# A change to a kernel

A Trainium2 kernel in raw Bass. Each change is traced through the code before it is run; then its result is given, and at the end why.

## The inputs

The reference program's inputs, by name, type and shape:

~~~text
L0_attn_x: float32 [2, 2048, 128]
L0_attn_W_in: float32 [512, 128]
L0_attn_conv_w: float32 [256, 1, 4]
L0_attn_conv_b: float32 [256]
L0_attn_W_x: float32 [96, 256]
L0_attn_W_dt: float32 [256, 64]
L0_attn_b_dt: float32 [256]
L0_attn_A_log: float32 [256, 16]
L0_attn_W_out: float32 [128, 256]
L0_ffn_Wg: float32 [8, 128, 512]
L0_ffn_Wu: float32 [8, 128, 512]
L0_ffn_Wd: float32 [8, 512, 128]
L0_c: float32 [2, 128]
L0_wmod: float32 [128, 768]
~~~

## The kernel

This version passes the check below. Parts that the changes do not touch are left out, as marked.

~~~python
from contextlib import ExitStack
import concourse.bass as bass
from concourse import mybir
F32 = mybir.dt.float32
F32R = mybir.dt.float32r
ALU = mybir.AluOpType
ACT = mybir.ActivationFunctionType
P = 128
B, S, H = 2, 2048, 128
D, N, R, K = 256, 16, 64, 4
NE, F = 8, 512
L = 512
NC = B * S // L
CB = S // L
HALVES = D // P
PAIRS = N // 2
UNITS = PAIRS * HALVES
TB = L // P
FB = F // P
NB = NE * FB
PARTS = 4
BLOCKS = NB // PARTS
SLOTS = 8
EPS = 1e-5
EXP_LN = "natural_log_exp_and_others"
MISC_PRE, MISC_POST = 6, 4
MISC = MISC_PRE + MISC_POST
def is_first(c):
    return isinstance(c, int) and c == 0
def build(nc, x, w_in, cols_in, w_x, w_dt, a_log, w_out, w_gu, w_d, c_t, w_mod, out, bc_dram):
    with ExitStack() as ctx:
        def sb(name, shape, dt=F32):
            return ctx.enter_context(nc.sbuf_tensor(name, shape, dt))
        def bank(name):
            return ctx.enter_context(nc.psum_tensor(name, [P, 512], F32))
        def sem(name):
            return ctx.enter_context(nc.semaphore(name))
        gu_hi = sb("gu_hi", [P, NE, 2, F], F32R)
        gu_lo = sb("gu_lo", [P, NE, 2, F], F32R)
        wd = sb("wd", [P, NB, H])
        w_in_sb = sb("w_in_sb", [P, 2 * D])
        w_x_sb = sb("w_x_sb", [P, HALVES, R + 2 * N])
        w_dt_sb = sb("w_dt_sb", [R, D])
        w_out_sb = sb("w_out_sb", [P, HALVES, H])
        w_out_ga = sb("w_out_ga", [P, B, HALVES, H])
        cols = sb("cols", [P, HALVES, K + 2])
        a_neg = sb("a_neg", [P, HALVES, N])
        ident = sb("ident", [P, P])
        c_sb = sb("c_sb", [P, B])
        sc = sb("sc", [P, B])
        sc_wide = sb("sc_wide", [P, B, P])
        mod_sb = sb("mod_sb", [P, B, 6])
        ga_row = sb("ga_row", [P, B, H])
        ga_sign = sb("ga_sign", [P, B, H])
        gb_sign = sb("gb_sign", [P, B])
        minus_half = sb("minus_half", [P, TB])
        tok_z = sb("tok_z", [P, 2, L])
        tok, tok2 = (tok_z[:, k].rearrange("p (t h) -> p t h", t=TB) for k in range(2))
        ln_in = sb("ln_in", [P, 2, TB, 6])
        ln_mv = sb("ln_mv", [P, 2, TB, 2])
        ln_ve = sb("ln_ve", [P, 2, TB])
        ln_rstd = sb("ln_rstd", [P, 2, TB])
        h1 = sb("h1", [P, L])
        xs_ext = sb("xs_ext", [P, K - 1 + L])
        halo = sb("halo", [P, CB + 1, HALVES, K - 1])
        xc = sb("xc", [P, HALVES, L])
        x_dbl = sb("x_dbl", [P, L])
        log_part = sb("log_part", [P, HALVES, L])
        delta = sb("delta", [P, HALVES, L])
        du = sb("du", [P, HALVES, L])
        ring = sb("ring", [P, SLOTS, 2, L])
# ... lines 72 to 75 left out
        gate = sb("gate", [P, HALVES, L])
        x1 = sb("x1", [P, 2, TB, H])
        h2 = sb("h2", [P, L])
        h2_hi = sb("h2_hi", [P, L], F32R)
        h2_lo = sb("h2_lo", [P, L], F32R)
        p_tile = sb("p_tile", [P, BLOCKS, L])
        f_t = xs_ext[:, 0:L]
        g_bank = [bank("g0"), bank("g1")]
        u_bank = [bank("u0"), bank("u1")]
        acc = bank("acc")
        dbu_bank = [bank("dbu0"), bank("dbu1")]
        misc = bank("misc")
        small_in, gu_in, wd_in = sem("small_in"), sem("gu_in"), sem("wd_in")
        dve_set, act_set, pe_set, pool_set = sem("dve_set"), sem("act_set"), sem("pe_set"), sem("pool_set")
# ... lines 90 to 98 left out
        h1_ready, xs_ready, halo_in, conv_step, conv_done, xc_ready = (
            sem("h1_ready"), sem("xs_ready"), sem("halo_in"), sem("conv_step"), sem("conv_done"), sem("xc_ready"))
        xdbl_ready, z_ready, sp_step, sp_ready, delta_ready, du_ready = (
            sem("xdbl_ready"), sem("z_ready"), sem("sp_step"), sem("sp_ready"), sem("delta_ready"), sem("du_ready"))
        exp_done, dbu_done, scan_step, scan_done, pool_step, unit_reduced = (
            sem("exp_done"), sem("dbu_done"), sem("scan_step"), sem("scan_done"), sem("pool_step"), sem("unit_reduced"))
        gate_ready, r_ready, x1_ready, h2_full, h2_step, h2_ready = (
            sem("gate_ready"), sem("r_ready"), sem("x1_ready"), sem("h2_full"), sem("h2_step"), sem("h2_ready"))
# ... lines 107 to 109 left out
        def chunk_rows(t, c):
            return t[bass.ts(c, P), :]
        def misc_pre(i, k):
            return k if isinstance(i, int) and i < 0 else MISC_PRE + MISC * i + 2 + k
        def misc_post(i, k):
            last = 0 if isinstance(i, int) and i == NC - 1 else MISC_PRE
            return MISC_PRE + MISC * i + k + (last if k >= 2 else 0)
        block = ctx.enter_context(nc.Block())
        @block.sync
        def _(sp):
            def load_x(c):
                if not is_first(c):
                    sp.wait_ge(delta_ready, HALVES * c)
                sp.dma_start(tok_z[:, 0], chunk_rows(x, c)).then_inc(x_loaded, 16)
            def load_residual(c, stored):
                if stored is not None:
                    sp.wait_ge(out_stored, stored)
                sp.dma_start(x1[:, c % 2].rearrange("p t h -> p (t h)"), chunk_rows(x, c)).then_inc(xres_loaded, 16)
            def store_bc(c):
                sp.wait_ge(xdbl_ready, c + 1)
                sp.dma_start(bc_dram[bass.ts(c, 2 * N), :], x_dbl[R:R + 2 * N, :]).then_inc(bc_stored, 16)
            def load_pair(c, j):
                if j == 0:
                    sp.wait_ge(bc_stored, 16 * (c + 1))
                    sp.sem_inc(bc_seen, 1)
                def rows(first):
                    return bc_dram[bass.ds(2 * N * c + first + 2 * j, 2), :].partition_broadcast(P)
                if not (is_first(c) and j < 2):
                    sp.wait_ge(dbu_done, 2 * N * c + 4 * (j - 1))
                sp.dma_start(b_tile[:, j % 2], rows(0)).then_inc(b_loaded[j % 2], 16)
                if not (is_first(c) and j < 4):
                    sp.wait_ge(unit_reduced, UNITS * c + 2 * (j - 3))
                sp.dma_start(c_tile[:, j % 4], rows(N)).then_inc(c_loaded[j % 4], 16)
            def store_out(c):
                sp.wait_ge(out_ready, c + 1)
                sp.dma_start(chunk_rows(out, c), x1[:, c % 2].rearrange("p t h -> p (t h)")).then_inc(out_stored, 16)
            load_x(0)
            for dst, src in ((c_sb, c_t), (w_in_sb, w_in), (cols, cols_in), (w_x_sb, w_x), (w_dt_sb, w_dt),
                             (a_neg, a_log), (w_out_sb, w_out)):
                sp.dma_start(dst[:], src).then_inc(small_in, 16)
            sp.dma_start(b_tile[:].rearrange("p a b l -> p (a b l)")[:, 0:6 * H], w_mod).then_inc(small_in, 16)
            for e in range(NE):
                sp.dma_start(ring[:, e], w_gu[:, e]).then_inc(gu_in, 16)
                sp.wait_ge(gu_in, 16 * (e + 1))
            load_residual(0, None)
            sp.dma_start(wd[:], w_d).then_inc(wd_in, 16)
            store_bc(0)
            sp.wait_ge(pe_set, 2)
            load_pair(0, 0)
            load_pair(0, 1)
            def body(i, pre=True, late=True):
                if pre:
                    load_x(i + 1)
                load_pair(i, 2)
                load_pair(i, 3)
                if late:
                    store_out(i - 2)
                    load_residual(i, 16 * (i - 1))
                load_pair(i, 4)
                load_pair(i, 5)
                if pre:
                    store_bc(i + 1)
                load_pair(i, 6)
                load_pair(i, 7)
                if pre:
                    load_pair(i + 1, 0)
                    load_pair(i + 1, 1)
# ... lines 177 to 183 left out
            store_out(NC - 1)
            sp.wait_ge(out_stored, 16 * NC)
            sp.wait_ge(bc_stored, 16 * NC)
        @block.tensor
        def _(pe):
            def use_misc(k):
                if not is_first(k):
                    pe.wait_ge(misc_drained, k)
            def turn(dst, src, s_done):
                for t in range(TB):
                    last = nc.tensor.transpose(dst(t), src(t), ident[:])
                last.then_inc(s_done, 1)
            def pre_turn(c, k):
                use_misc(k)
                pe.wait_ge(xn_ready[0], c + 1)
                turn(lambda t: misc[:, t * P:(t + 1) * P], lambda t: tok[:, t, :], misc_filled)
            def in_proj(c, k, block_):
                use_misc(k)
                pe.wait_ge(h1_ready, c + 1)
                nc.tensor.matmul(misc[:], w_in_sb[:, block_ * P:(block_ + 1) * P], h1[:], start=True,
                                 stop=True).then_inc(misc_filled, 1)
            def x_proj(c, k):
                use_misc(k)
                pe.wait_ge(xc_ready, 2 * c + 2)
                for hf in range(HALVES):
                    last = nc.tensor.matmul(misc[0:R + 2 * N, :], w_x_sb[:, hf, :], xc[:, hf, :],
                                            start=(hf == 0), stop=(hf == 1))
                last.then_inc(misc_filled, 1)
            def dt_proj(c, k, hf):
                use_misc(k)
                pe.wait_ge(xdbl_ready, c + 1)
                nc.tensor.matmul(misc[:], w_dt_sb[:, hf * P:(hf + 1) * P], x_dbl[0:R, :], start=True,
                                 stop=True).then_inc(misc_filled, 1)
            def out_proj(c, k):
                use_misc(k)
                pe.wait_ge(r_ready, 2 * c + 2)
                for t in range(TB):
                    for hf in range(HALVES):
                        r_t = gate[:, hf, :].rearrange("p (q t) -> p t q", t=TB)[:, t, :]
                        last = nc.tensor.matmul(misc[:, t * P:(t + 1) * P], r_t, w_out_ga[:, c // CB, hf, :],
                                                start=(hf == 0), stop=(hf == 1))
                last.then_inc(misc_filled, 1)
            def post_turn(c, k):
                use_misc(k)
                pe.wait_ge(xn_ready[1], c + 1)
                turn(lambda t: misc[:, t * P:(t + 1) * P], lambda t: tok2[:, t, :], misc_filled)
# ... lines 230 to 240 left out
            def down(c, b):
                pe.wait_ge(p_ready, NB * c + b + 1)
                last = nc.tensor.matmul(acc[:], wd[:, b, :], p_tile[:, b % BLOCKS, :], start=(b == 0),
                                        stop=(b == NB - 1))
                if b == NB - 1:
                    last.then_inc(acc_ready, 1)
            def ffn_tail(c):
                pe.wait_ge(ft_ready, c + 1)
                turn(lambda t: acc[:, t * P:(t + 1) * P],
                     lambda t: f_t.rearrange("p (q t) -> p t q", t=TB)[:, t, :], ft_turned)
            pe.wait_ge(small_in, 16 * 8)
            pe.wait_ge(act_set, 1)
            w_mod_sb = b_tile[:].rearrange("p a b l -> p (a b l)")[:, 0:6 * H]
# ... lines 254 to 256 left out
            last.then_inc(pe_set, 1)
            pe.wait_ge(dve_set, 4)
            for b in range(B):
                last = nc.tensor.matmul(u_bank[0][:, b * H:(b + 1) * H], sc_wide[:, b, :],
# ... lines 261 to 266 left out
            x_proj(0, 3)
            dt_proj(0, 4, 0)
            dt_proj(0, 5, 1)
            def body(i, pre=True, ffn=True):
                tasks = {}
                tasks[0, -1] = lambda: in_proj(i, misc_post(i, 0), 2)
                tasks[0, 1] = lambda: in_proj(i, misc_post(i, 1), 3)
                if pre:
                    tasks[0, 9] = lambda: pre_turn(i + 1, misc_pre(i, 0))
                    tasks[0, 11] = lambda: in_proj(i + 1, misc_pre(i, 1), 0)
                    tasks[0, 14] = lambda: in_proj(i + 1, misc_pre(i, 2), 1)
                    tasks[1, 3] = lambda: x_proj(i + 1, misc_pre(i, 3))
                    tasks[1, 6] = lambda: dt_proj(i + 1, misc_pre(i, 4), 0)
                    tasks[1, 8] = lambda: dt_proj(i + 1, misc_pre(i, 5), 1)
                tasks[3, 5] = lambda: out_proj(i, misc_post(i, 2))
                tasks[3, 15] = lambda: post_turn(i, misc_post(i, 3))
                for part in range(PARTS):
                    for k in range(-1, 2 * BLOCKS):
                        if ffn and k >= 0:
                            (gate_up if k < BLOCKS else down)(i - 1, part * BLOCKS + k % BLOCKS)
                        if (part, k) in tasks:
                            tasks[part, k]()
                if ffn:
                    ffn_tail(i - 1)
# ... lines 291 to 301 left out
        def _(act):
            def turned(c, k, which, dst, s_done):
                act.wait_ge(misc_filled, k + 1)
                b = c // CB
                nc.scalar.activation(dst[:].rearrange("p (q t) -> p t q", t=TB),
                                     misc[:].rearrange("p (t q) -> p t q", t=TB), ACT.Identity,
                                     scale=mod_sb[:, b, which + 1:which + 2],
                                     bias=mod_sb[:, b, which:which + 1]).then_inc(s_done, 1)
                act.wait_ge(s_done, c + 1)
                act.sem_inc(misc_drained, 1)
            def pre_h(c, k):
                turned(c, k, 0, h1, h1_ready)
            def post_h(c, k):
                if not is_first(c):
                    act.wait_ge(h2_ready, c)
                turned(c, k, 3, h2, h2_full)
            def take_xs(c, k, hf):
                act.wait_ge(misc_filled, k + 1)
                if not (is_first(c) and hf == 0):
                    act.wait_ge(conv_done, HALVES * c + hf)
                nc.scalar.activation(xs_ext[:, K - 1:], misc[:], ACT.Copy).then_inc(xs_ready, 1)
                act.wait_ge(xs_ready, HALVES * c + hf + 1)
                act.sem_inc(misc_drained, 1)
            def silu_xc(c, hf):
                act.wait_ge(conv_done, HALVES * c + hf + 1)
                nc.scalar.activation(xc[:, hf, :], xc[:, hf, :], ACT.Silu).then_inc(xc_ready, 1)
            def take_xdbl(c, k):
                act.wait_ge(misc_filled, k + 1)
                if not is_first(c):
                    act.wait_ge(bc_stored, 16 * c)
                nc.scalar.activation(x_dbl[0:R + 2 * N, :], misc[0:R + 2 * N, :], ACT.Copy).then_inc(xdbl_ready, 1)
                act.wait_ge(xdbl_ready, c + 1)
                act.sem_inc(misc_drained, 1)
            def take_z(c, k, hf):
                act.wait_ge(misc_filled, k + 1)
                bias = cols[:, hf, K + 1:K + 2]
                nc.scalar.activation(tok_z[:, hf, :], misc[:], ACT.Identity, bias=bias)
                if not is_first(c):
                    act.wait_ge(delta_ready, HALVES * c)
                nc.scalar.activation(log_part[:, hf, :], misc[:], ACT.Abs, bias=bias).then_inc(z_ready, 1)
                act.wait_ge(z_ready, HALVES * c + hf + 1)
                act.sem_inc(misc_drained, 1)
            def softplus(c):
                act.wait_ge(z_ready, HALVES * (c + 1))
                for hf in range(HALVES):
                    nc.scalar.activation(log_part[:, hf, :], log_part[:, hf, :], ACT.Exp, scale=-1.0).then_inc(sp_step, 1)
                for hf in range(HALVES):
                    act.wait_ge(sp_step, HALVES * c + hf + 1)
                    nc.scalar.activation(log_part[:, hf, :], log_part[:, hf, :], ACT.Ln, bias=1.0).then_inc(sp_ready, 1)
            def exps(c, j):
                for hf in range(HALVES):
                    u = HALVES * j + hf
                    act.wait_ge(delta_ready, HALVES * c + HALVES)
                    if is_first(c) and u < SLOTS:
                        act.wait_ge(lo_done, u + 1)
                    else:
                        act.wait_ge(unit_reduced, UNITS * c + u - SLOTS + 1)
                    for m in range(2):
                        n = 2 * j + m
                        last = nc.scalar.activation(ring[:, u % SLOTS, m, :], delta[:, hf, :], ACT.Exp,
                                                    scale=a_neg[:, hf, n:n + 1])
                    last.then_inc(exp_done, 1)
            def silu_gate(c, k, hf):
                act.wait_ge(misc_filled, k + 1)
                nc.scalar.activation(gate[:, hf, :], misc[:], ACT.Silu).then_inc(gate_ready, 1)
                act.wait_ge(gate_ready, HALVES * c + hf + 1)
                act.sem_inc(misc_drained, 1)
            def silu_g(c, b):
                act.wait_ge(g_ready, NB * c + b + 1)
                nc.scalar.activation(p_tile[:, b % BLOCKS, :], g_bank[b % 2][:], ACT.Silu).then_inc(silu_done, 1)
            def ffn_out(c):
                act.wait_ge(acc_ready, c + 1)
                nc.scalar.activation(f_t, acc[:], ACT.Identity, scale=mod_sb[:, c // CB, 5:6]).then_inc(ft_ready, 1)
            act.wait_ge(small_in, 16 * 8)
            nc.scalar.activation(sc[:], c_sb[:], ACT.Silu).then_inc(act_set, 1)
            nc.scalar.activation(a_neg[:], a_neg[:], ACT.Exp).then_inc(act_set, 1)
            act.wait_ge(act_set, 2)
            nc.scalar.activation(a_neg[:], a_neg[:], ACT.Copy, scale=-1.0).then_inc(act_set, 1)
            for e in range(NE):
                act.wait_ge(gu_in, 16 * (e + 1))
                nc.scalar.activation(gu_hi[:, e], ring[:, e], ACT.Copy).then_inc(hi_done, 1)
            act.wait_ge(dve_set, 10)
            act.wait_ge(act_set, 3)
            pre_h(0, 0)
# ... lines 386 to 396 left out
            def body(i, pre=True, ffn=True):
                for part in range(PARTS):
                    if part < 3 or pre:
                        nc.scalar.preload_act_table_set(EXP_LN)
                    if part < 3:
                        exps(i, 2 * part + 2)
                        exps(i, 2 * part + 3)
                        if part == 2 and pre:
                            softplus(i + 1)
                    elif pre:
                        exps(i + 1, 0)
                        exps(i + 1, 1)
                    nc.scalar.preload_act_table(ACT.Silu)
                    if part == 0:
                        silu_gate(i, misc_post(i, 0), 0)
                    if part == 1 and pre:
                        silu_xc(i + 1, 0)
                        silu_xc(i + 1, 1)
                    for k in range(BLOCKS):
                        if ffn:
                            silu_g(i - 1, part * BLOCKS + k)
                        if part == 0 and k == 1:
                            silu_gate(i, misc_post(i, 1), 1)
                        if part == 1 and pre and k in (3, 6):
                            if k == 3:
                                take_xdbl(i + 1, misc_pre(i, 3))
                            else:
                                take_z(i + 1, misc_pre(i, 4), 0)
                    if part == 0 and pre:
                        pre_h(i + 1, misc_pre(i, 0))
                        take_xs(i + 1, misc_pre(i, 1), 0)
                        take_xs(i + 1, misc_pre(i, 2), 1)
                    if part == 1 and pre:
                        take_z(i + 1, misc_pre(i, 5), 1)
                    if part == 3:
                        if ffn:
                            ffn_out(i - 1)
                        post_h(i, misc_post(i, 3))
            body(0, ffn=False)
            with act.Fori(1, NC - 1) as i:
                body(i)
            body(NC - 1, pre=False)
            for b in range(NB):
                silu_g(NC - 1, b)
            ffn_out(NC - 1)
        @block.vector
        def _(dve):
            def norm_stats(which, c, src):
                step, base = ln_step[which], 4 * c
                stats, mv = ln_in[:, which], ln_mv[:, which]
                for t in range(TB):
                    last = nc.vector.bn_stats(stats[:, t, :], src(t))
                last.then_inc(step, 1)
                dve.wait_ge(step, base + 1)
                dve.sem_inc(step, 1)
                for t in range(TB):
                    last = nc.vector.bn_aggr(mv[:, t, :], stats[:, t, :])
                last.then_inc(step, 1)
                dve.wait_ge(step, base + 3)
                nc.vector.tensor_scalar(ln_ve[:, which, :], mv[:, :, 1], EPS, None, ALU.add).then_inc(step, 1)
            def norm_apply(which, c, src, dst):
                dve.wait_ge(ln_ready[which], c + 1)
                for t in range(TB):
                    last = nc.vector.tensor_scalar(dst(t), src(t), ln_mv[:, which, t, 0:1],
                                                   ln_rstd[:, which, t:t + 1], ALU.subtract, ALU.mult)
                last.then_inc(xn_ready[which], 1)
            def pre_stats(c):
                dve.wait_ge(x_loaded, 16 * (c + 1))
                norm_stats(0, c, lambda t: tok[:, t, :])
            def pre_apply(c):
                norm_apply(0, c, lambda t: tok[:, t, :], lambda t: tok[:, t, :])
            def conv(c, hf):
                n_step, n_halo = (K - 1) * (HALVES * c + hf), 2 * (HALVES * c + hf)
                nc.vector.tensor_copy(xs_ext[:, 0:K - 1], halo[:, c % CB, hf, :]).then_inc(halo_in, 1)
                dve.wait_ge(halo_in, n_halo + 1)
                dve.wait_ge(xs_ready, HALVES * c + hf + 1)
                nc.vector.tensor_copy(halo[:, c % CB + 1, hf, :], xs_ext[:, L:]).then_inc(halo_in, 1)
                nc.vector.tensor_scalar(xc[:, hf, :], xs_ext[:, K - 1:], cols[:, hf, K - 1:K], cols[:, hf, K:K + 1],
                                        ALU.mult, ALU.add).then_inc(conv_step, 1)
                for k in range(K - 1):
                    dve.wait_ge(conv_step, n_step + k + 1)
                    nc.vector.scalar_tensor_tensor(out=xc[:, hf, :], in0=xs_ext[:, k:k + L],
                                                   scalar=cols[:, hf, k:k + 1], in1=xc[:, hf, :], op0=ALU.mult,
                                                   op1=ALU.add).then_inc(conv_step if k < K - 2 else conv_done, 1)
                dve.wait_ge(halo_in, n_halo + 2)
                dve.wait_ge(conv_done, HALVES * c + hf + 1)
            def finish_delta(c, hf):
                if hf == 0 and not is_first(c):
                    dve.wait_ge(exp_done, UNITS * c)
                dve.wait_ge(sp_ready, HALVES * c + hf + 1)
                nc.vector.scalar_tensor_tensor(out=delta[:, hf, :], in0=tok_z[:, hf, :], scalar=0.0,
                                               in1=log_part[:, hf, :], op0=ALU.max,
                                               op1=ALU.add).then_inc(delta_ready, 1)
            def take_du(c, hf):
                dve.wait_ge(delta_ready, HALVES * c + hf + 1)
                nc.vector.tensor_tensor(du[:, hf, :], delta[:, hf, :], xc[:, hf, :], ALU.mult).then_inc(du_ready, 1)
            def dbu(c, j, hf, m):
                if m == 0:
                    dve.wait_ge(b_loaded[j % 2], 16 * (PAIRS // 2 * c + j // 2 + 1))
                    dve.wait_ge(du_ready, HALVES * c + HALVES)
                if not (is_first(c) and j == 0 and hf == 0):
                    dve.wait_ge(scan_step, 2 * N * c + 2 * (HALVES * j + hf) + m - 1)
                nc.vector.tensor_tensor(dbu_bank[m][:], du[:, hf, :], b_tile[:, j % 2, m, :],
                                        ALU.mult).then_inc(dbu_done, 1)
            def scan(c, j, hf, m):
                u = HALVES * j + hf
                if m == 0:
                    dve.wait_ge(exp_done, UNITS * c + u + 1)
                dve.wait_ge(dbu_done, 2 * N * c + 2 * u + m + 1)
                n = 2 * j + m
                h = ring[:, u % SLOTS, m, :]
                nc.vector.tensor_tensor_scan(h, h, dbu_bank[m][:], carry[:, c % CB, hf, n:n + 1], ALU.mult,
                                             ALU.add).then_inc(scan_step, 1)
            def keep_carry(c, j, hf):
                u = HALVES * j + hf
                dve.wait_ge(scan_step, 2 * N * c + 2 * u + 2)
                nc.vector.tensor_copy(carry[:, c % CB + 1, hf, 2 * j:2 * j + 2],
                                      ring[:, u % SLOTS, :, L - 1]).then_inc(scan_done, 1)
            def times_u(c, b):
                dve.wait_ge(silu_done, NB * c + b + 1)
                dve.wait_ge(u_ready, NB * c + b + 1)
                p = p_tile[:, b % BLOCKS, :]
                nc.vector.tensor_tensor(p, u_bank[b % 2][:], p, ALU.mult).then_inc(p_ready, 1)
            def residual(c, k):
                dve.wait_ge(misc_filled, k + 1)
                dve.wait_ge(xres_loaded, 16 * (c + 1))
                t = x1[:, c % 2].rearrange("p t h -> p (t h)")
                nc.vector.tensor_tensor(t, misc[:], t, ALU.add).then_inc(x1_ready, 1)
                dve.wait_ge(x1_ready, c + 1)
                dve.sem_inc(misc_drained, 1)
            def post_stats(c):
                norm_stats(1, c, lambda t: x1[:, c % 2, t, :])
            def post_apply(c):
                norm_apply(1, c, lambda t: x1[:, c % 2, t, :], lambda t: tok2[:, t, :])
            def split_h2(c):
                dve.wait_ge(h2_full, c + 1)
                nc.vector.tensor_copy(h2_hi[:], h2[:]).then_inc(h2_step, 1)
                dve.wait_ge(h2_step, c + 1)
                nc.vector.tensor_tensor(h2_lo[:], h2[:], h2_hi[:].bitcast(F32), ALU.subtract).then_inc(h2_ready, 1)
            def add_ffn(c):
                dve.wait_ge(ft_turned, c + 1)
                t = x1[:, c % 2].rearrange("p t h -> p (t h)")
                nc.vector.tensor_tensor(t, acc[:], t, ALU.add).then_inc(out_ready, 1)
            nc.vector.memset(halo[:], 0.0).then_inc(dve_set, 1)
            nc.vector.memset(carry[:], 0.0).then_inc(dve_set, 1)
            nc.vector.memset(sc_wide[:], 1.0).then_inc(dve_set, 1)
            dve.wait_ge(act_set, 1)
            dve.wait_ge(dve_set, 3)
            for b in range(B):
                last = nc.vector.tensor_scalar(sc_wide[:, b, :], sc_wide[:, b, :], sc[:, b:b + 1], None, ALU.mult)
            last.then_inc(dve_set, 1)
            pre_stats(0)
            pre_apply(0)
            dve.wait_ge(pe_set, 1)
            nc.vector.tensor_copy(mod_sb[:], acc[:, 0:6 * B].rearrange("p (k b) -> p b k", b=B)).then_inc(dve_set, 1)
            dve.wait_ge(dve_set, 5)
            for k in (1, 4):
                last = nc.vector.tensor_scalar(mod_sb[:, :, k], mod_sb[:, :, k], 1.0, None, ALU.add)
            last.then_inc(dve_set, 1)
            def clamp(v, sign, count):
                nc.vector.tensor_scalar(sign, v, 0.0, 2.0, ALU.is_ge, ALU.mult).then_inc(dve_set, 1)
                dve.wait_ge(dve_set, count + 1)
                nc.vector.tensor_scalar(sign, sign, -1.0, None, ALU.add).then_inc(dve_set, 1)
                dve.wait_ge(dve_set, count + 2)
                nc.vector.tensor_tensor(v, v, sign, ALU.mult).then_inc(dve_set, 1)
                dve.wait_ge(dve_set, count + 3)
                nc.vector.scalar_tensor_tensor(out=v, in0=v, scalar=0.25, in1=sign, op0=ALU.max,
                                               op1=ALU.mult).then_inc(dve_set, 1)
                dve.wait_ge(dve_set, count + 4)
            clamp(mod_sb[:, :, 5], gb_sign[:], 6)
            dve.wait_ge(pe_set, 2)
            nc.vector.tensor_copy(ga_row[:], u_bank[0][:, 0:B * H].rearrange("p (b h) -> p b h", b=B)).then_inc(dve_set, 1)
            dve.wait_ge(dve_set, 11)
            clamp(ga_row[:], ga_sign[:], 11)
            for b in range(B):
                for hf in range(HALVES):
                    last = nc.vector.tensor_tensor(w_out_ga[:, b, hf, :], w_out_sb[:, hf, :], ga_row[:, b, :], ALU.mult)
            last.then_inc(dve_set, 1)
            dve.wait_ge(dve_set, 16)
            conv(0, 0)
            conv(0, 1)
# ... lines 578 to 580 left out
            late = []
            def unit(c, j, hf, mults):
                def mult():
                    if mults:
                        mults.pop(0)()
                dbu(c, j, hf, 0)
                keep_late()
                mult()
                dbu(c, j, hf, 1)
                mult()
                scan(c, j, hf, 0)
                mult()
                scan(c, j, hf, 1)
                mult()
                late.append((c, j, hf))
            def keep_late():
                if late:
                    keep_carry(*late.pop())
            for j in range(2):
                for hf in range(HALVES):
                    unit(0, j, hf, [])
            keep_late()
            def body(i, pre=True, ffn=True):
                for part in range(PARTS):
                    mults = [lambda b=b: times_u(i - 1, b)
                             for b in range(part * BLOCKS, (part + 1) * BLOCKS)] if ffn else []
                    c, j = (i, 2 * part + 2) if part < 3 else (i + 1, 0)
                    scans = part < 3 or pre
                    if part == 3 and pre:
                        take_du(i + 1, 0)
                        take_du(i + 1, 1)
                        dve.wait_ge(scan_done, UNITS * (i + 1))
                    if scans:
                        unit(c, j, 0, [])
                    if part == 0 and pre:
                        keep_late()
                        pre_stats(i + 1)
                    if scans:
                        unit(c, j, 1, [])
                        keep_late()
                    if part == 0 and pre:
                        pre_apply(i + 1)
                    if part == 1 and pre:
                        conv(i + 1, 1)
                    if part == 2 and pre:
                        finish_delta(i + 1, 0)
                        finish_delta(i + 1, 1)
                    if scans:
                        unit(c, j + 1, 0, mults)
                        keep_late()
                    else:
                        for _ in range(BLOCKS // 2):
                            mults.pop(0)()
                    if part == 3:
                        residual(i, misc_post(i, 2))
                        post_stats(i)
                    if scans:
                        unit(c, j + 1, 1, mults)
                        keep_late()
                    while mults:
                        mults.pop(0)()
                    if part == 0 and pre:
                        conv(i + 1, 0)
                    if part == 3:
                        post_apply(i)
                        split_h2(i)
                if ffn:
                    add_ffn(i - 1)
            body(0, ffn=False)
            with dve.Fori(1, NC - 1) as i:
                body(i)
            body(NC - 1, pre=False)
# ... lines 653 to 656 left out
        def _(pool):
            def rstd(which, c):
                pool.wait_ge(ln_step[which], 4 * (c + 1))
                nc.gpsimd.tensor_tensor(ln_rstd[:, which, :], ln_ve[:, which, :], minus_half[:],
                                        ALU.pow).then_inc(ln_ready[which], 1)
            def reduce_unit(c, j, hf):
                u = HALVES * j + hf
                step = 2 * (UNITS * c + u)
                pool.wait_ge(scan_done, UNITS * c + u + 1)
                if hf == 0:
                    pool.wait_ge(c_loaded[j % 4], 16 * (PAIRS // 4 * c + j // 4 + 1))
                hc = ring[:, u % SLOTS]
                nc.gpsimd.tensor_tensor(hc, hc, c_tile[:, j % 4], ALU.mult).then_inc(pool_step, 1)
                pool.wait_ge(pool_step, step + 1)
                if j == 0:
                    nc.gpsimd.tensor_tensor(y[:, hf, :], hc[:, 0, :], hc[:, 1, :], ALU.add).then_inc(unit_reduced, 1)
                    pool.sem_inc(pool_step, 1)
                else:
                    nc.gpsimd.tensor_tensor(hc[:, 0, :], hc[:, 0, :], hc[:, 1, :], ALU.add).then_inc(pool_step, 1)
                    pool.wait_ge(pool_step, step + 2)
                    pool.wait_ge(unit_reduced, UNITS * c + u - 1)
                    nc.gpsimd.tensor_tensor(y[:, hf, :], y[:, hf, :], hc[:, 0, :], ALU.add).then_inc(unit_reduced, 1)
            def gated(c):
                pool.wait_ge(unit_reduced, UNITS * (c + 1))
                pool.wait_ge(gate_ready, HALVES * (c + 1))
                for hf in range(HALVES):
                    nc.gpsimd.tensor_tensor(gate[:, hf, :], gate[:, hf, :], y[:, hf, :], ALU.mult).then_inc(r_ready, 1)
            nc.gpsimd.memset(minus_half[:], -0.5).then_inc(pool_set, 1)
            nc.gpsimd.memset(ident[:], 0.0).then_inc(pool_set, 1)
            pool.wait_ge(pool_set, 2)
            nc.gpsimd.affine_select(out=ident[:], in_=ident[:], compare_op=ALU.not_equal, fill=1.0, base=0,
                                    pattern=[[-1, P]], channel_multiplier=1).then_inc(pool_set, 1)
            rstd(0, 0)
            for e in range(NE):
                pool.wait_ge(hi_done, e + 1)
                nc.gpsimd.tensor_tensor(gu_lo[:, e], ring[:, e], gu_hi[:, e].bitcast(F32),
                                        ALU.subtract).then_inc(lo_done, 1)
            for j in range(2):
                for hf in range(HALVES):
                    reduce_unit(0, j, hf)
            def body(i, pre=True):
                for part in range(PARTS):
                    c, j = (i, 2 * part + 2) if part < 3 else (i + 1, 0)
                    if part == 3:
                        gated(i)
                    for k in range(2 * HALVES):
                        if part < 3 or pre:
                            reduce_unit(c, j + k // HALVES, k % HALVES)
                        if part == 0 and k == 0 and pre:
                            rstd(0, i + 1)
                        if part == 3 and k == 1:
                            rstd(1, i)
            with pool.Fori(0, NC - 1) as i:
                body(i)
            body(NC - 1, pre=False)
def kernel(**inputs):
    import numpy as np
    import concourse.bacc as bacc
    from concourse.bass_utils import run_bass_kernel_spmd
    a = {k: np.asarray(v) for k, v in inputs.items()}
    def halves(t):
        return t.reshape(HALVES, P, -1).transpose(1, 0, 2)
    cols = np.concatenate([halves(a["L0_attn_conv_w"].reshape(D, K)), halves(a["L0_attn_conv_b"].reshape(D, 1)),
                           halves(a["L0_attn_b_dt"].reshape(D, 1))], axis=2)
# ... lines 721 to 736 left out
    t = {k: nc.dram_tensor("in_" + k, v.shape, F32, kind="ExternalInput").ap() for k, v in arrays.items()}
    out = nc.dram_tensor("out_tokens", (NC * P, TB * H), F32, kind="ExternalOutput").ap()
    bc_dram = nc.dram_tensor("bc_rows", (NC * 2 * N, L), F32, kind="Internal").ap()
# ... lines 740 to 744 left out
~~~

## The check

Each version is built for the chip and then run in the instruction-level simulator with its race detector on. The run must end, and the outputs must be finite and agree with the reference within bounds. A version can fail by a data race, a semaphore race, a deadlock, NaN or inf, wrong values, a read of memory that it has not written, or a refusal by the build. The simulator fills memory that was never written with NaN and refuses most reads of bytes that still belong to an earlier tile.

## Change 1, to the kernel above

~~~diff
--- before.py
+++ after.py
@@ -41,17 +41,13 @@
         w_in_sb = sb("w_in_sb", [P, 2 * D])
         w_x_sb = sb("w_x_sb", [P, HALVES, R + 2 * N])
         w_dt_sb = sb("w_dt_sb", [R, D])
-        w_out_sb = sb("w_out_sb", [P, HALVES, H])
         w_out_ga = sb("w_out_ga", [P, B, HALVES, H])
         cols = sb("cols", [P, HALVES, K + 2])
         a_neg = sb("a_neg", [P, HALVES, N])
         ident = sb("ident", [P, P])
         c_sb = sb("c_sb", [P, B])
         sc = sb("sc", [P, B])
-        sc_wide = sb("sc_wide", [P, B, P])
         mod_sb = sb("mod_sb", [P, B, 6])
-        ga_row = sb("ga_row", [P, B, H])
-        ga_sign = sb("ga_sign", [P, B, H])
         gb_sign = sb("gb_sign", [P, B])
         minus_half = sb("minus_half", [P, TB])
         tok_z = sb("tok_z", [P, 2, L])
@@ -61,7 +57,7 @@
         ln_ve = sb("ln_ve", [P, 2, TB])
         ln_rstd = sb("ln_rstd", [P, 2, TB])
         h1 = sb("h1", [P, L])
-        xs_ext = sb("xs_ext", [P, K - 1 + L])
+        xs_ext = sb("xs_ext", [P, HALVES, K - 1 + L])
         halo = sb("halo", [P, CB + 1, HALVES, K - 1])
         xc = sb("xc", [P, HALVES, L])
         x_dbl = sb("x_dbl", [P, L])
@@ -79,7 +75,8 @@
         h2_hi = sb("h2_hi", [P, L], F32R)
         h2_lo = sb("h2_lo", [P, L], F32R)
         p_tile = sb("p_tile", [P, BLOCKS, L])
-        f_t = xs_ext[:, 0:L]
+        sc_wide, ga_row, ga_sign, w_out_sb = (p_tile[:, k, 0:2 * P].rearrange("p (b h) -> p b h", b=2) for k in range(4))
+        f_t = xs_ext[:, 0, 0:L]
         g_bank = [bank("g0"), bank("g1")]
         u_bank = [bank("u0"), bank("u1")]
         acc = bank("acc")
@@ -145,8 +142,9 @@
                 sp.dma_start(chunk_rows(out, c), x1[:, c % 2].rearrange("p t h -> p (t h)")).then_inc(out_stored, 16)
             load_x(0)
             for dst, src in ((c_sb, c_t), (w_in_sb, w_in), (cols, cols_in), (w_x_sb, w_x), (w_dt_sb, w_dt),
-                             (a_neg, a_log), (w_out_sb, w_out)):
+                             (a_neg, a_log)):
                 sp.dma_start(dst[:], src).then_inc(small_in, 16)
+            sp.dma_start(w_out_sb, w_out).then_inc(small_in, 16)
             sp.dma_start(b_tile[:].rearrange("p a b l -> p (a b l)")[:, 0:6 * H], w_mod).then_inc(small_in, 16)
             for e in range(NE):
                 sp.dma_start(ring[:, e], w_gu[:, e]).then_inc(gu_in, 16)
@@ -270,16 +268,16 @@
             def body(i, pre=True, ffn=True):
                 tasks = {}
                 tasks[0, -1] = lambda: in_proj(i, misc_post(i, 0), 2)
-                tasks[0, 1] = lambda: in_proj(i, misc_post(i, 1), 3)
+                tasks[0, 0] = lambda: in_proj(i, misc_post(i, 1), 3)
                 if pre:
-                    tasks[0, 9] = lambda: pre_turn(i + 1, misc_pre(i, 0))
-                    tasks[0, 11] = lambda: in_proj(i + 1, misc_pre(i, 1), 0)
-                    tasks[0, 14] = lambda: in_proj(i + 1, misc_pre(i, 2), 1)
+                    tasks[0, 2] = lambda: pre_turn(i + 1, misc_pre(i, 0))
+                    tasks[0, 4] = lambda: in_proj(i + 1, misc_pre(i, 1), 0)
+                    tasks[0, 6] = lambda: in_proj(i + 1, misc_pre(i, 2), 1)
                     tasks[1, 3] = lambda: x_proj(i + 1, misc_pre(i, 3))
                     tasks[1, 6] = lambda: dt_proj(i + 1, misc_pre(i, 4), 0)
                     tasks[1, 8] = lambda: dt_proj(i + 1, misc_pre(i, 5), 1)
                 tasks[3, 5] = lambda: out_proj(i, misc_post(i, 2))
-                tasks[3, 15] = lambda: post_turn(i, misc_post(i, 3))
+                tasks[3, 13] = lambda: post_turn(i, misc_post(i, 3))
                 for part in range(PARTS):
                     for k in range(-1, 2 * BLOCKS):
                         if ffn and k >= 0:
@@ -317,9 +315,9 @@
                 turned(c, k, 3, h2, h2_full)
             def take_xs(c, k, hf):
                 act.wait_ge(misc_filled, k + 1)
-                if not (is_first(c) and hf == 0):
-                    act.wait_ge(conv_done, HALVES * c + hf)
-                nc.scalar.activation(xs_ext[:, K - 1:], misc[:], ACT.Copy).then_inc(xs_ready, 1)
+                if not is_first(c):
+                    act.wait_ge(conv_done, HALVES * c)
+                nc.scalar.activation(xs_ext[:, hf, K - 1:], misc[:], ACT.Copy).then_inc(xs_ready, 1)
                 act.wait_ge(xs_ready, HALVES * c + hf + 1)
                 act.sem_inc(misc_drained, 1)
             def silu_xc(c, hf):
@@ -407,31 +405,29 @@
                         exps(i + 1, 0)
                         exps(i + 1, 1)
                     nc.scalar.preload_act_table(ACT.Silu)
+                    behind = {}
                     if part == 0:
-                        silu_gate(i, misc_post(i, 0), 0)
+                        behind[-1] = lambda: silu_gate(i, misc_post(i, 0), 0)
+                        behind[0] = lambda: silu_gate(i, misc_post(i, 1), 1)
+                        if pre:
+                            behind[2] = lambda: pre_h(i + 1, misc_pre(i, 0))
+                            behind[4] = lambda: take_xs(i + 1, misc_pre(i, 1), 0)
+                            behind[6] = lambda: take_xs(i + 1, misc_pre(i, 2), 1)
                     if part == 1 and pre:
                         silu_xc(i + 1, 0)
                         silu_xc(i + 1, 1)
-                    for k in range(BLOCKS):
-                        if ffn:
+                        behind[3] = lambda: take_xdbl(i + 1, misc_pre(i, 3))
+                        behind[6] = lambda: take_z(i + 1, misc_pre(i, 4), 0)
+                        behind[7] = lambda: take_z(i + 1, misc_pre(i, 5), 1)
+                    for k in range(-1, BLOCKS):
+                        if ffn and k >= 0:
                             silu_g(i - 1, part * BLOCKS + k)
-                        if part == 0 and k == 1:
-                            silu_gate(i, misc_post(i, 1), 1)
-                        if part == 1 and pre and k in (3, 6):
-                            if k == 3:
-                                take_xdbl(i + 1, misc_pre(i, 3))
-                            else:
-                                take_z(i + 1, misc_pre(i, 4), 0)
-                    if part == 0 and pre:
-                        pre_h(i + 1, misc_pre(i, 0))
-                        take_xs(i + 1, misc_pre(i, 1), 0)
-                        take_xs(i + 1, misc_pre(i, 2), 1)
-                    if part == 1 and pre:
-                        take_z(i + 1, misc_pre(i, 5), 1)
+                        if k in behind:
+                            behind[k]()
                     if part == 3:
+                        post_h(i, misc_post(i, 3))
                         if ffn:
                             ffn_out(i - 1)
-                        post_h(i, misc_post(i, 3))
             body(0, ffn=False)
             with act.Fori(1, NC - 1) as i:
                 body(i)
@@ -467,15 +463,15 @@
                 norm_apply(0, c, lambda t: tok[:, t, :], lambda t: tok[:, t, :])
             def conv(c, hf):
                 n_step, n_halo = (K - 1) * (HALVES * c + hf), 2 * (HALVES * c + hf)
-                nc.vector.tensor_copy(xs_ext[:, 0:K - 1], halo[:, c % CB, hf, :]).then_inc(halo_in, 1)
+                nc.vector.tensor_copy(xs_ext[:, hf, 0:K - 1], halo[:, c % CB, hf, :]).then_inc(halo_in, 1)
                 dve.wait_ge(halo_in, n_halo + 1)
                 dve.wait_ge(xs_ready, HALVES * c + hf + 1)
-                nc.vector.tensor_copy(halo[:, c % CB + 1, hf, :], xs_ext[:, L:]).then_inc(halo_in, 1)
-                nc.vector.tensor_scalar(xc[:, hf, :], xs_ext[:, K - 1:], cols[:, hf, K - 1:K], cols[:, hf, K:K + 1],
+                nc.vector.tensor_copy(halo[:, c % CB + 1, hf, :], xs_ext[:, hf, L:]).then_inc(halo_in, 1)
+                nc.vector.tensor_scalar(xc[:, hf, :], xs_ext[:, hf, K - 1:], cols[:, hf, K - 1:K], cols[:, hf, K:K + 1],
                                         ALU.mult, ALU.add).then_inc(conv_step, 1)
                 for k in range(K - 1):
                     dve.wait_ge(conv_step, n_step + k + 1)
-                    nc.vector.scalar_tensor_tensor(out=xc[:, hf, :], in0=xs_ext[:, k:k + L],
+                    nc.vector.scalar_tensor_tensor(out=xc[:, hf, :], in0=xs_ext[:, hf, k:k + L],
                                                    scalar=cols[:, hf, k:k + 1], in1=xc[:, hf, :], op0=ALU.mult,
                                                    op1=ALU.add).then_inc(conv_step if k < K - 2 else conv_done, 1)
                 dve.wait_ge(halo_in, n_halo + 2)
@@ -517,6 +513,11 @@
                 dve.wait_ge(u_ready, NB * c + b + 1)
                 p = p_tile[:, b % BLOCKS, :]
                 nc.vector.tensor_tensor(p, u_bank[b % 2][:], p, ALU.mult).then_inc(p_ready, 1)
+            def gated(c):
+                dve.wait_ge(gate_ready, HALVES * (c + 1))
+                dve.wait_ge(unit_reduced, UNITS * (c + 1))
+                for hf in range(HALVES):
+                    nc.vector.tensor_tensor(gate[:, hf, :], gate[:, hf, :], y[:, hf, :], ALU.mult).then_inc(r_ready, 1)
             def residual(c, k):
                 dve.wait_ge(misc_filled, k + 1)
                 dve.wait_ge(xres_loaded, 16 * (c + 1))
@@ -539,7 +540,7 @@
                 nc.vector.tensor_tensor(t, acc[:], t, ALU.add).then_inc(out_ready, 1)
             nc.vector.memset(halo[:], 0.0).then_inc(dve_set, 1)
             nc.vector.memset(carry[:], 0.0).then_inc(dve_set, 1)
-            nc.vector.memset(sc_wide[:], 1.0).then_inc(dve_set, 1)
+            nc.vector.memset(sc_wide, 1.0).then_inc(dve_set, 1)
             dve.wait_ge(act_set, 1)
             dve.wait_ge(dve_set, 3)
             for b in range(B):
@@ -565,9 +566,9 @@
                 dve.wait_ge(dve_set, count + 4)
             clamp(mod_sb[:, :, 5], gb_sign[:], 6)
             dve.wait_ge(pe_set, 2)
-            nc.vector.tensor_copy(ga_row[:], u_bank[0][:, 0:B * H].rearrange("p (b h) -> p b h", b=B)).then_inc(dve_set, 1)
+            nc.vector.tensor_copy(ga_row, u_bank[0][:, 0:B * H].rearrange("p (b h) -> p b h", b=B)).then_inc(dve_set, 1)
             dve.wait_ge(dve_set, 11)
-            clamp(ga_row[:], ga_sign[:], 11)
+            clamp(ga_row, ga_sign, 11)
             for b in range(B):
                 for hf in range(HALVES):
                     last = nc.vector.tensor_tensor(w_out_ga[:, b, hf, :], w_out_sb[:, hf, :], ga_row[:, b, :], ALU.mult)
@@ -601,49 +602,53 @@
                     unit(0, j, hf, [])
             keep_late()
             def body(i, pre=True, ffn=True):
-                for part in range(PARTS):
-                    mults = [lambda b=b: times_u(i - 1, b)
-                             for b in range(part * BLOCKS, (part + 1) * BLOCKS)] if ffn else []
-                    c, j = (i, 2 * part + 2) if part < 3 else (i + 1, 0)
-                    scans = part < 3 or pre
-                    if part == 3 and pre:
-                        take_du(i + 1, 0)
-                        take_du(i + 1, 1)
-                        dve.wait_ge(scan_done, UNITS * (i + 1))
-                    if scans:
-                        unit(c, j, 0, [])
+                def mults(part, first, n):
+                    return [lambda b=b: times_u(i - 1, b)
+                            for b in range(part * BLOCKS + first, part * BLOCKS + first + n)] if ffn else []
+                for part in range(PARTS - 1):
+                    j = 2 * part + 2
+                    if part == 0 and pre:
+                        pre_stats(i + 1)
+                    if part == 1 and pre:
+                        conv(i + 1, 1)
+                    unit(i, j, 0, [])
                     if part == 0 and pre:
                         keep_late()
-                        pre_stats(i + 1)
-                    if scans:
-                        unit(c, j, 1, [])
-                        keep_late()
-                    if part == 0 and pre:
                         pre_apply(i + 1)
-                    if part == 1 and pre:
-                        conv(i + 1, 1)
+                    unit(i, j, 1, [])
+                    keep_late()
                     if part == 2 and pre:
                         finish_delta(i + 1, 0)
                         finish_delta(i + 1, 1)
-                    if scans:
-                        unit(c, j + 1, 0, mults)
-                        keep_late()
-                    else:
-                        for _ in range(BLOCKS // 2):
-                            mults.pop(0)()
-                    if part == 3:
-                        residual(i, misc_post(i, 2))
-                        post_stats(i)
-                    if scans:
-                        unit(c, j + 1, 1, mults)
-                        keep_late()
-                    while mults:
-                        mults.pop(0)()
+                    unit(i, j + 1, 0, mults(part, 0, 4))
+                    unit(i, j + 1, 1, mults(part, 4, 4))
+                    keep_late()
                     if part == 0 and pre:
                         conv(i + 1, 0)
-                    if part == 3:
-                        post_apply(i)
-                        split_h2(i)
+                if pre:
+                    take_du(i + 1, 0)
+                    take_du(i + 1, 1)
+                    dve.wait_ge(scan_done, UNITS * (i + 1))
+                    unit(i + 1, 0, 0, [])
+                    unit(i + 1, 0, 1, [])
+                    unit(i + 1, 1, 0, mults(3, 0, 4))
+                    keep_late()
+                else:
+                    for mult in mults(3, 0, 4):
+                        mult()
+                gated(i)
+                for mult in mults(3, 4, 2):
+                    mult()
+                residual(i, misc_post(i, 2))
+                post_stats(i)
+                for mult in mults(3, 6, 2):
+                    mult()
+                if pre:
+                    unit(i + 1, 1, 1, [lambda: post_apply(i)])
+                    keep_late()
+                else:
+                    post_apply(i)
+                split_h2(i)
                 if ffn:
                     add_ffn(i - 1)
             body(0, ffn=False)
@@ -676,11 +681,6 @@
                     pool.wait_ge(pool_step, step + 2)
                     pool.wait_ge(unit_reduced, UNITS * c + u - 1)
                     nc.gpsimd.tensor_tensor(y[:, hf, :], y[:, hf, :], hc[:, 0, :], ALU.add).then_inc(unit_reduced, 1)
-            def gated(c):
-                pool.wait_ge(unit_reduced, UNITS * (c + 1))
-                pool.wait_ge(gate_ready, HALVES * (c + 1))
-                for hf in range(HALVES):
-                    nc.gpsimd.tensor_tensor(gate[:, hf, :], gate[:, hf, :], y[:, hf, :], ALU.mult).then_inc(r_ready, 1)
             nc.gpsimd.memset(minus_half[:], -0.5).then_inc(pool_set, 1)
             nc.gpsimd.memset(ident[:], 0.0).then_inc(pool_set, 1)
             pool.wait_ge(pool_set, 2)
@@ -695,17 +695,18 @@
                 for hf in range(HALVES):
                     reduce_unit(0, j, hf)
             def body(i, pre=True):
+                if pre:
+                    rstd(0, i + 1)
                 for part in range(PARTS):
                     c, j = (i, 2 * part + 2) if part < 3 else (i + 1, 0)
+                    if part < 3 or pre:
+                        reduce_unit(c, j, 0)
+                        reduce_unit(c, j, 1)
+                        reduce_unit(c, j + 1, 0)
                     if part == 3:
-                        gated(i)
-                    for k in range(2 * HALVES):
-                        if part < 3 or pre:
-                            reduce_unit(c, j + k // HALVES, k % HALVES)
-                        if part == 0 and k == 0 and pre:
-                            rstd(0, i + 1)
-                        if part == 3 and k == 1:
-                            rstd(1, i)
+                        rstd(1, i)
+                    if part < 3 or pre:
+                        reduce_unit(c, j + 1, 1)
             with pool.Fori(0, NC - 1) as i:
                 body(i)
             body(NC - 1, pre=False)
~~~

### Trace

1. The hunks, in order.
 - Allocations: `w_out_sb`, `sc_wide`, `ga_row` and `ga_sign` lose their own tensors. `xs_ext` becomes [P, HALVES, 515].
 - Aliases: the four names become views of `p_tile` slots 0 to 3 (columns 0:256), and `f_t` becomes `xs_ext[:, 0, 0:L]`.
 - SP: the `w_out` load moves out of the tuple.
 - PE `body`: misc tasks move to (0,0), (0,2), (0,4), (0,6) and (3,13).
 - ACT: `take_xs` uses its own half and waits `conv_done` at `HALVES * c`. A `behind` table places the drains, and `post_h` goes ahead of `ffn_out`.
 - DVE: `conv` is indexed by half, `gated` is new, setup names become views, and `body` is reordered.
 - Pool: `gated` is removed, `rstd(0, i + 1)` goes first, and `rstd(1, i)` goes after three reductions.

2. Setup views. Each view is [P, 2, 128], equal to the old shapes. Slot 0 is `sc_wide`, 1 `ga_row`, 2 `ga_sign`, 3 `w_out_sb`. Their writers are the memset, the `tensor_copy`, `clamp` and the DMA, under the same names and before the reads. Could `silu_g` overwrite them too early? `body(0, ffn=False)` has no `silu_g`. The first is `silu_g(0, 0)` in body 1, behind `g_ready`, which needs the FFN input split by `split_h2(0)` on DVE. DVE reaches that after `dve.wait_ge(dve_set, 16)`, itself after `pe_set` 2. The `gate_up` lines are left out, but `h2_hi` and `h2_lo` of chunk 0 are produced only there. The DMA count is 6 + 1 + 1 = 8, matching `16 * 8`.

3. Space: the second `xs_ext` half adds 2060 bytes per partition. The removed tensors free 4 × 1024. The total falls.

4. `xs_ext` halves. `take_xs(c, hf)` waits `conv_done` at 2c, meaning both halves of chunk c-1 are finished. For c = 1 that is 2, for c = 2 it is 4. For c = 0 nothing was there. Each `conv` reads the half that `xs_ready` 2c+hf+1 covers.
 The alias `f_t` shares half 0. `ffn_out(i-1)` in part 3 comes after `silu_xc(i + 1, 0)`, which waits `conv_done` 2(i+1)+1, so the readers of half 0 are done. The last body has no such conv. PE reads `f_t` in `ffn_tail`; the next `take_xs` into half 0 waits `misc_filled` from a later matmul, and the Trainium skill's TensorE page states that MATMULs complete in program order. DVE's halo write follows `add_ffn`, which waits `ft_turned`. Half 0 is covered.

5. Misc order on PE and ACT. The PE sequence in a body is still post 0, post 1, pre 0 to 5, post 2, post 3. ACT's `behind` at -1, 0, 2, 4, 6 and then 3, 6, 7 consumes in that same order. The second dt projection is filled at (1,8), and ACT drains it at k = 7 after `silu_g` of that block, whose `gate_up` is PE k = 7. No cycle there.

6. Part 0 deadlock question, at i = 1. Pool starts with `rstd(0, 2)`, waiting on `ln_step[0]`. DVE starts with `pre_stats(2)`, needing `load_x(2)`, which waits `delta_ready` 4, already met by `finish_delta(1, *)` in body 0. So Pool is released, `pre_apply(2)` gets `ln_ready`, and PE's `pre_turn` at k = 2 gets `xn_ready`. DVE's first two multiplies, in `unit(1, 3, 0)`, come after `pre_apply` and need `gate_up` 0 and 1, silu and the exps. It advances.

7. Part 3 deadlock question. DVE does `times_u` 24 to 27, then `gated(i)`, then 28 and 29, then `residual`. PE does gate/up 24 to 29 (k = 0 to 5), then `out_proj`, which waits `r_ready` from `gated`. Blocks 28 and 29 reuse banks of 26 and 27, already multiplied. Blocks 30 and 31 follow `out_proj`, and `mults(3, 6, 2)` follows `residual`. `post_apply(i)` waits `rstd(1, i)`; Pool reaches it after reducing (i+1, 1, 0), whose `scan_done` comes from the `keep_late()` before `gated`. No cycle.

8. `late` bookkeeping. Each unit's first `dbu` is followed by `keep_late()`, so an omitted trailing call is made up by the next unit. At the end of every body `late` is empty. With `pre=False` the last `keep_late()` is in part 2. Consistent for the loop.

9. The removed Pool `gated`. Before, Pool ran `gated(i)` at the start of part 3, reading `y[:, hf, :]`, then `reduce_unit(i + 1, 0, 0)`, which writes `y[:, hf, :]` when `j == 0`. One engine held both, read first. Now the read is on DVE. What keeps Pool's write for chunk i+1 behind DVE's read for chunk i?
 `reduce_unit(i + 1, 0, 0)` waits `scan_done` at UNITS*(i+1)+1, `c_loaded[0]`, and `pool_step`. It then runs `tensor_tensor(y[:, hf, :], hc[:, 0, :], hc[:, 1, :], ALU.add)`. Nothing names `r_ready`, whose printed waiter is PE's `out_proj`.

10. By hand at i = 0. UNITS = 16. DVE in part 3: `take_du(1, *)`, `wait_ge(scan_done, 16)`, `unit(1, 0, 0)`, `unit(1, 0, 1)` (its first `dbu` is followed by `keep_carry(1, 0, 0)`, so `scan_done` = 17), `unit(1, 1, 0)` (`scan_done` = 18), `keep_late()` (19), then `gated(0)`.
 Pool, after unit 15 of chunk 0 (`unit_reduced` = 16), waits `scan_done` 17 and writes `y[:, 0]`, then 18 and writes `y[:, 1]`, then 19 and adds pair 1 into `y[:, 0]`. Every one of these triggers is raised by DVE before it issues `gated(0)`.
 `gated(0)` waits `unit_reduced` ≥ 16, a lower bound that also holds at 17, 18 or 19. It does not stop Pool.

11. Could `c_loaded` delay Pool until after `gated`? `load_pair(1, 0)` waits `bc_stored`, `dbu_done` 32 + 4·(0-1) = 28 and `unit_reduced` 16 + 2·(0-3) = 10. None involves `gated`. Could `y` hold two chunks? Its declaration is among the left-out lines, but the printed accesses on both engines use the same `y[:, hf, :]`, without a chunk index. So the write of chunk 1 and the read of chunk 0 touch the same bytes with no order between Pool and DVE.
 The Trainium skill's architecture overview says engines run in parallel and synchronize only through semaphores. No edge exists here.

12. Consequence for values: Pool probably replaces the sum of chunk 0 before DVE reads it, so the gate would also be wrong. That is met only when outputs are compared, later than the detector. The other moved reads of `gate` are ordered: `gate_ready` before, `r_ready` after, and the next `silu_gate` follows PE's later `misc_filled`.

13. Weighing. The views, halves and drain schedule hold, and no cycle was found. The unordered `y` accesses arise in body 0 on every schedule, since ordering is absent rather than merely late. Wrong values rank second. The forecast is a data race on `y` between Pool's first-pair reduction of the next chunk and DVE's `gated`.

Verdict before the run: it fails with a data race (chance of passing: 3 in 100).

### Result

The version failed with a data race.

~~~text
RaceCondition: Single-core race (core 0)
WRITE(y) without proper synchronization with prior op READ(y) which is DVE instruction #175, but this WRITE is only synchronized with DVE instructions through #165.
Prior Instruction I-2790 : DVE TensorTensor wait:S[unit_reduced]>=16 out=[dt.float32@gate_set:[[1024, 128], [1, 512]]] in=[dt.float32@gate_set:[[1024, 128], [1, 512]], dt.float32@y_set:[[1024, 128], [1, 512]]] op=AluOpType.mult  update:S[r_ready]++1
Current Instruction I-4503 :  PL TensorTensor wait:S[pool_step]>=R[Pool_tmp_4500] out=[dt.float32@y_set:[[1024, 128], [1, 512]]] in=[dt.float32@ring_set:[[8192, 128], [1, 512]], dt.float32@ring_set+512:[[8192, 128], [1, 512]]] op=AluOpType.add  update:S[unit_reduced]++1
~~~

## Trying a fix

Steps 9 to 11 found this: the WRITE is Pool's `j == 0` add into `y`, the READ #175 is DVE's `gated`, and Pool is ordered only through #165. Before the first-pair write of chunk c, Pool must wait for `r_ready` at `HALVES * c`, both reads of chunk c-1.

~~~diff
--- before.py
+++ after.py
@@ -675,4 +675,6 @@
                 pool.wait_ge(pool_step, step + 1)
                 if j == 0:
+                    if not is_first(c):
+                        pool.wait_ge(r_ready, HALVES * c)
                     nc.gpsimd.tensor_tensor(y[:, hf, :], hc[:, 0, :], hc[:, 1, :], ALU.add).then_inc(unit_reduced, 1)
                     pool.sem_inc(pool_step, 1)
~~~

`r_ready` reaches `HALVES * c` only when both multiplies of `gated(c - 1)` are complete, so no `y` half is overwritten early. The new risk is a cycle, but the three units before `gated` need `exps` and loads whose `unit_reduced` thresholds end at 16c - 4, all from the old chunk. `rstd(1, i)` is awaited only after `gated`. Chunk 0 skips the wait. The remaining doubt is a second fault hidden behind the first, partly in left-out lines. Chance of passing: 86 in 100.

The patched version passed the check.

The run confirms that the added wait orders Pool's write and that no deadlock or second fault appears in the simulator; the patched version was not run on a chip. The patch cures the fault. `gated` stays on DVE, but Pool's first-pair add no longer overlaps it. The `hf == 0` add also waits for the second multiply; `HALVES * (c - 1) + hf + 1` would ask for its own half alone.

## Why change 1 failed

The rule that decides the case is in the Trainium skill's architecture overview: engines run in parallel and synchronize only through semaphores. In the kernel before the change Pool ran `gated(i)` itself, ahead of `reduce_unit(i + 1, 0, 0)`.

A chip would be harmed: Pool can replace chunk 0's sum before DVE reads it (not run).

The trace in hindsight. Step 9 asked what keeps Pool's write behind DVE's read, and step 10 decided it by counting `scan_done`. Both hold.

The message settles step 11's doubt about two chunks of `y`: both accesses name the same `y_set` range. Step 12's "probably replaces the sum" was a guess and is not run. Steps 2 and 7 leaned partly on the left-out `gate_up` lines; the patched version, which keeps that code, shows no race or deadlock there in the simulator.

To carry over. When the reader of an accumulator moves to another engine, look for the wait, direct or through a chain of other waits, by which the next round's first writer learns that this read has finished; a lower-bound wait on the reader's side does not hold the writer back.
